# A change to a kernel

A Trainium2 kernel in raw Bass. Each change is traced through the code before it is run; then its result is given, and at the end why.

## The kernel

This version passes the check below. Parts that the changes do not touch are left out, as marked.

~~~python
from contextlib import ExitStack
import concourse.bass as bass
from concourse import mybir
F32 = mybir.dt.float32
BF16 = mybir.dt.bfloat16
F32R = mybir.dt.float32r
I32 = mybir.dt.int32
U32 = mybir.dt.uint32
ALU = mybir.AluOpType
ACT = mybir.ActivationFunctionType
AX_X = mybir.AxisListType.X
P = 128
EPS = 1e-5
MASKED = -1e10
TOP_K = 2
ROW = 2
def flamingo_gated_layer(nc, x, ctx_in, mask, g_xattn, g_ffn, Wq, bq, Wk, bk, Wv, bv, Wfc, bfc,
                         gate_kernel, w0, w1, wo, out):
    B, S, D = x.shape
    K2 = ctx_in.shape[1]
    HD = 16
    H = D // HD
    QT = S // P
    NT = B * QT
    DC = D // P
    E, _, F = w0.shape
# ... lines 27 to 39 stand in the diff
    VW = HD + 1
    T_GROUPS = [(0, 4), (4, 8), (8, CH)]
    REGION = NT + 1
    MOE_T = NT * TOP_K + E - 1
    SPARE = MOE_T - NT * TOP_K
# ... lines 45 to 55 left out
    with ExitStack() as ctx, ExitStack() as attention:
        memory = ctx
        def sb(name, shape, dt=F32):
            return memory.enter_context(nc.sbuf_tensor(name, shape, dt))
# ... lines 60 to 77 left out
        wT = {n: sb(f"{n}T", [P, DC, D]) for n in ("wk", "wq", "wv", "wfc")}
        gate_sb = sb("gate_sb", [P, DC, E])
        bias = sb("bias", [P, 3, DC])
# ... lines 81 to 83 left out
        upper = sb("upper", [P, P], BF16)
        ones = sb("ones", [P, P], BF16)
# ... lines 86 to 90 left out
        own = sb("own", [P, HC])
# ... lines 92 to 105 left out
        xb = sb("xb", [P, 2, QT, D])
        xg = sb("xg", [P, 2, QT, D])
        cb = sb("cb", [K2, 2, D])
        xn = sb("xn", [P, QT, D])
        xnT = sb("xnT", [P, DC, S])
        ctxT = sb("ctxT", [P, DC, K2])
        vparts = sb("vparts", [K2, 3, D], BF16)
        vrest = sb("vrest", [K2, D])
# ... lines 114 to 120 stand in the diff
        prob = sb("prob", [P, 2, CH * P])
        probT = sb("probT", [P, CH, P])
        mx = sb("mx", [P, 2, H])
        neg_mx = sb("neg_mx", [P, 2, H - S_FULL * HB])
        rden = sb("rden", [P, H])
# ... lines 126 to 128 left out
        st1 = sb("st1", [P, QT, 6])
        mv1 = sb("mv1", [P, QT, 2])
# ... lines 131 to 141 left out
        xn2T = sb("xn2T", [P, DC, P])
        logit = sb("logit", [P, E])
# ... lines 144 to 147 left out
        chosen_any = sb("chosen_any", [P, E], BF16)
# ... lines 149 to 152 left out
        pos = sb("pos", [P, E])
        base = sb("base", [P, E])
# ... lines 155 to 165 left out
        tile_i = sb("tile_i", [P, MOE_T], I32)
        tile_f = sb("tile_f", [P, MOE_T])
        past = sb("past", [P, MOE_T, E])
        texp = sb("texp", [P, MOE_T])
        texp2 = sb("texp2", [P, MOE_T])
        tblk = sb("tblk", [P, MOE_T])
        raw = sb("raw", [P, 4, DC, D])
        mask_sb = prob[:].rearrange("p t n -> p (t n)").bitcast(I32)[:, 0:B * K2]
        attention.close()
# ... lines 175 to 185 stand in the diff
        x1_out, pad_out, scattered = [sem("x1_out0"), sem("x1_out1")], sem("pad_out"), [sem(f"scattered{j}") for j in range(4)]
        iota_done, ident_done, dv_const = sem("iota_done"), sem("ident_done"), sem("dv_const")
        wT_ps, wT_sb, tanh_done, valid_done = sem("wT_ps"), sem("wT_sb"), sem("tanh_done"), sem("valid_done")
        stat1, mvar1, eps1, rstd1, xn_done = sem("stat1"), sem("mvar1"), sem("eps1"), sem("rstd1"), sem("xn_done")
        xg_done, kbd_done, mrow_done = sem("xg_done"), sem("kbd_done"), sem("mrow_done")
        ctxT_ps, ctxT_sb, xT_ps, xT_sb = sem("ctxT_ps"), sem("ctxT_sb"), sem("xT_ps"), sem("xT_sb")
        k_ps, k_sb, q_ps, q_sb, v_ps, v_sb = (sem(n) for n in ("k_ps", "k_sb", "q_ps", "q_sb", "v_ps", "v_sb"))
        q_lo, k_raw, k_hi = sem("q_lo"), sem("k_raw"), sem("k_hi")
# ... lines 194 to 196 left out
        s_ps, s_max, s_sub, p_done = sem("s_ps"), sem("s_max"), sem("s_sub"), sem("p_done")
        s_neg, s_heads = sem("s_neg"), sem("s_heads")
        t_ps, t_sb, o_ps, o_rec, o_sb = sem("t_ps"), sem("t_sb"), sem("o_ps"), sem("o_rec"), sem("o_sb")
        oT_ps, oT_sb, y_ps, x1_done = sem("oT_ps"), sem("oT_sb"), sem("y_ps"), sem("x1_done")
        stat2, mvar2, eps2, rstd2, xn2_done = sem("stat2"), sem("mvar2"), sem("eps2"), sem("rstd2"), sem("xn2_done")
        n2T_ps, n2T_sb, g_ps, r_ps = sem("n2T_ps"), sem("n2T_sb"), sem("g_ps"), sem("r_ps")
        l_cp, l_max, l_idx, l_idf, l_oh, l_any, gap_done = (
            sem(n) for n in ("l_cp", "l_max", "l_idx", "l_idf", "l_oh", "l_any", "gap_done"))
        egap_done, w_sum, w_rec, w_one, w_done = (sem(n) for n in ("egap_done", "w_sum", "w_rec", "w_one", "w_done"))
        pos_done, base_done, pick_done, slotf_done, slot_done = (
            sem(n) for n in ("pos_done", "base_done", "pick_done", "slotf_done", "slot_done"))
        row_copy, row_id = sem("row_copy"), sem("row_id")
        passed = {e.engine: sem(f"passed{n}") for n, e in enumerate((nc.sync, nc.gpsimd, nc.vector))}
        tab, tab_done = sem("tab"), sem("tab_done")
# ... lines 211 to 217 stand in the diff
        PEELED = 2
        def batches(eng, body):
            for b in range(PEELED * UNR):
# ... lines 221 to 226 left out
        def tiles(eng, body, n=MOE_T, unroll=4):
# ... lines 228 to 236 left out
        def known(v, least):
            return not isinstance(v, int) or v >= least
        def below(v, end):
            return not isinstance(v, int) or v < end
        def after(eng, *waits):
            for done, v in waits:
                eng.wait_ge(done, v)
            if waits:
                eng.sem_inc(passed[eng.engine], 1)
# ... lines 246 to 252 left out
        def _(sp):
            def load_batch(b, u):
                sp.dma_start(xb[:, u], x_t[b] if isinstance(b, int) else x_t[bass.ds(b, 1)].rearrange("o p t d -> p (o t) d")).then_inc(x_in[u], 16)
                sp.dma_start(cb[:, u], ctx_in[b] if isinstance(b, int) else ctx_in[bass.ds(b, 1)].rearrange("o k d -> k (o d)")).then_inc(ctx_in_s[u], 16)
            sp.dma_start(xb[:, 0], x_t[0]).then_inc(x_in[0], 16)
            sp.dma_start(cb[:, 0], ctx_in[0]).then_inc(ctx_in_s[0], 16)
            for n, w in enumerate((Wk, Wq, Wv, Wfc)):
# ... lines 260 to 265 stand in the diff
            for s in range(SPARE):
                t0 = (E * REGION + s) * P
                sp.dma_start(routed[t0:t0 + P, :], pad_rows[:]).then_inc(pad_out, 16)
            def load_piece(q):
                for n, w in enumerate((w0, w1)):
                    rows_ = w.rearrange("e k f -> (e k) f")
                    sp.dma_start(w_raw[:, n], rows_[bass.ds(q * P, P), :]).then_inc(raw_w, 16)
                rows_ = wo.rearrange("e k d -> (e k) d")
                src = rows_[bass.ds(q * 2 * P, 2 * P), :].rearrange("(o p) d -> p o d", o=2)
                sp.dma_start(w_raw[:, 2].rearrange("p (o d) -> p o d", o=2), src).then_inc(raw_w, 16)
            def store_piece(q):
                sp.wait_ge(w_lo, FR * (q + 1))
                dst = split_w[q] if isinstance(q, int) else split_w[bass.ds(q, 1)].rearrange("o p n -> p (o n)")
                sp.dma_start(dst, w_part[:].rearrange("p s r f -> p (s r f)").bitcast(F32)).then_inc(split_out, 16)
            def fetch_part(q, part):
                if q or part:
                    sp.wait_ge(w_in, 16 * (2 * q + part))
                sp.dma_start(w_all[:, q, part].rearrange("p r f -> p (r f)").bitcast(F32), split_w[q][:, part * QW:(part + 1) * QW]).then_inc(w_in, 16)
            load_piece(0)
            def store_x1(i, slot_):
                sp.wait_ge(x1_done, i + 1)
                dst = out[i * P:(i + 1) * P, :] if isinstance(i, int) else out[bass.ds(i * P, P), :]
                sp.dma_start(dst, x1[:, slot_]).then_inc(x1_out[slot_], 16)
            def batch(b, u, n):
# ... lines 290 to 300 left out
                if early:
                    sp.wait_ge(split_out, 16 * (LOOPS - 1))
# ... lines 303 to 312 left out
            sp.wait_ge(pad_out, 16 * (1 + E + SPARE))
            for done in x1_out:
                sp.wait_ge(done, 16 * B)
            for done in (*scattered, tab_done):
                sp.wait_ge(done, 32 * NT // 4 if done is not tab_done else 1)
            for done in et_in:
                sp.wait_ge(done, 16)
            sp.wait_ge(split_out, 16 * NQ)
# ... lines 321 to 324 left out
        def _(gp):
# ... lines 326 to 329 left out
            gp.iota(head_i[:], [[P, CH], [-K2, H]], base=0, channel_multiplier=1).then_inc(iota_done, 1)
            gp.iota(own_i[:], [[-HD, HC]], base=0, channel_multiplier=1).then_inc(iota_done, 1)
            gp.iota(token_i[:], [[P, NT]], base=0, channel_multiplier=1).then_inc(iota_done, 1)
            gp.iota(expert_i[:], [[0, 2], [1, E]], base=0, channel_multiplier=0).then_inc(iota_done, 1)
            gp.iota(tile_i[:], [[1, MOE_T]], base=0, channel_multiplier=0).then_inc(iota_done, 1)
            gp.iota(pad_i[:], [[0, 1]], base=NT * P, channel_multiplier=1).then_inc(iota_done, 1)
            gp.memset(upper[:], 1.0).then_inc(iota_done, 1)
            gp.wait_ge(iota_done, N_IOTA)
            gp.affine_select(out=upper[:], in_=upper[:], compare_op=ALU.is_gt, fill=0.0, base=0,
                             pattern=[[1, P]], channel_multiplier=-1).then_inc(ident_done, 1)
            def rstd_1(b):
                after(gp, (mvar1, QT * (b + 1)))
                gp.tensor_scalar(ve1[:], mv1[:, :, 1], EPS, 1.0, ALU.add, ALU.mult).then_inc(eps1, 1)
                gp.tensor_scalar(neg1[:], mv1[:, :, 0], 0.0, -1.0, ALU.add, ALU.mult).then_inc(eps1, 1)
                if known(b, 1):
                    gp.wait_ge(xn_done, QT * b)
                gp.wait_ge(eps1, 2 * (b + 1))
                gp.tensor_tensor(rs1[:], ve1[:], half_neg[:], ALU.pow).then_inc(neg1_done, 1)
# ... lines 348 to 359 stand in the diff
                    gp.wait_ge(x1_done, QT * (b - 1))
                for t in range(QT):
                    gp.tensor_tensor(xg[:, u, t], xb[:, u, t], bfc_rows[:], ALU.add).then_inc(xg_done, 1)
# ... lines 363 to 368 left out
            def rstd_2(i):
                after(gp, (mvar2, i + 1))
                gp.tensor_scalar(ve2[:], mv2[:, 1:2], EPS, 1.0, ALU.add, ALU.mult).then_inc(eps2, 1)
                gp.tensor_scalar(neg2[:], mv2[:, 0:1], 0.0, -1.0, ALU.add, ALU.mult).then_inc(eps2, 1)
# ... lines 373 to 377 left out
                gp.tensor_tensor(shift2[:], neg2[:], rs2[:], ALU.mult).then_inc(rstd2, 1)
            def number_rows(i, u4):
                after(gp, (xn2_done, i + 1))
                gp.tensor_copy(rows[:, u4, :, D], token_id[:, bass.ds(i, 1)].to_broadcast([P, TOP_K])).then_inc(row_id, 1)
            def weigh(i, u4):
                after(gp, (egap_done, i + 1))
                gp.tensor_scalar(wsum[:], egap[:], 1.0, 1.0, ALU.add, ALU.mult).then_inc(w_sum, 1)
# ... lines 385 to 387 left out
                gp.tensor_tensor(rows[:, u4, 0, D + 1:D + 2], wrec[:], tanhg[:, 1:2], ALU.mult).then_inc(w_one, 1)
                gp.wait_ge(w_one, i + 1)
                gp.tensor_tensor(rows[:, u4, 1, D + 1:D + 2], rows[:, u4, 0, D + 1:D + 2], egap[:], ALU.mult).then_inc(w_done, 1)
# ... lines 391 to 398 left out
            def batch(b, u, n):
                more, more2 = below(b, B - 1), below(b, B - 2)
# ... lines 401 to 432 left out
            def load_rows(t, u):
                if known(t, 2):
                    after(gp, (etT_ps, t - 1), (eid_done, 2 * (t - 1)))
                r = gp.value_load(tblk_i[0:1, bass.ds(t, 1)], min_val=0, max_val=E * REGION + SPARE - 1)
                gp.dma_start(et[:, u % 2], routed[bass.ds(r * P, P), :]).then_inc(et_in[u % 2], 16)
            def add_rows(t, u):
                after(gp, (ey_done, t + 1), (eid_done, 2 * (t + 1)), *([(added, 16 * t)] if known(t, 1) else []))
                gp.indirect_dma_start(out=out, out_offset=bass.IndirectOffsetOnAxis(ap=eid[:, u:u + 1], axis=0),
                                      in_=ey[:, u % 2, :], in_offset=None, compute_op=ALU.add).then_inc(added, 16)
# ... lines 442 to 444 left out
            gp.wait_ge(pad_out, 16 * (1 + E + SPARE))
            for done in scattered:
                gp.wait_ge(done, 32 * NT // 4)
# ... lines 448 to 457 stand in the diff
            gp.wait_ge(added, 16 * MOE_T)
        @block.scalar
        def _(act):
            act.dma_start(mask_sb, mask.rearrange("b k -> (b k)").rearrange("(o n) -> o n", o=1).to_broadcast([P, B * K2])).then_inc(mask_in, 16)
            act.dma_start(gates[:, 0:1], gx.to_broadcast([P, 1])).then_inc(gates_in, 16)
# ... lines 463 to 476 stand in the diff
                if known(b, 1):
                    act.wait_ge(v_nat, b)
                act.copy(ctxT[:].rearrange("p c k -> p (c k)"), psK[:, 0:DC * K2]).then_inc(ctxT_sb, 1)
            def norm_1(b, u):
# ... lines 481 to 483 left out
                for t in range(QT):
                    act.activation(xn[:, t], xb[:, u, t], ACT.Identity, bias=shift1[:, t:t + 1], scale=rs1[:, t:t + 1]).then_inc(xn_done, 1)
            def x_evac(b):
                act.wait_ge(xT_ps, b + 1)
                act.copy(xnT[:].rearrange("p c s -> p (c s)"), psA[:]).then_inc(xT_sb, 1)
            def q_evac(b, u):
                act.wait_ge(q_ps, b + 1)
                for a in range(DC):
                    act.activation(qT[:, u, 0, a], psA[:, a * S:(a + 1) * S], ACT.Identity, bias=bias[:, 0, a:a + 1]).then_inc(q_sb, 1)
            def t_evac(i, g):
# ... lines 494 to 497 left out
                act.copy(probT[:, c0:c1].rearrange("p c q -> p (c q)"), psT[:, 0:(c1 - c0) * P]).then_inc(t_sb, 1)
            def exp_scores(i, t):
                act.wait_ge(s_neg, i + 1)
                for j, h in enumerate(range(S_FULL * HB, H)):
                    act.activation(prob[:, t, h * K2:(h + 1) * K2], psS[:, S_FULL, j * K2:(j + 1) * K2], ACT.Exp,
                                   bias=neg_mx[:, t, j:j + 1], scale=scale).then_inc(s_heads, 1)
                act.wait_ge(s_sub, i + 1)
                shifted = prob[:, t, 0:S_FULL * HB * K2]
                act.activation(shifted, shifted, ACT.Exp, scale=scale).then_inc(p_done, 1)
            def norm_2(i, t, u4, n):
                act.wait_ge(rstd2, i + 1)
                if known(n, 1):
                    act.wait_ge(scattered[u4], 32 * n)
                act.activation(rows[:, u4, 0, 0:D], x1[:, t], ACT.Identity, bias=shift2[:], scale=rs2[:]).then_inc(xn2_done, 1)
# ... lines 512 to 522 stand in the diff
                    act.wait_ge(w_done, i)
                act.activation(egap[:], gap[:], ACT.Exp).then_inc(egap_done, 1)
            def o_evac(i):
                act.wait_ge(oT_ps, i + 1)
                for c in range(DC):
                    act.activation(onT[:, c], psY[:, c * P:(c + 1) * P], ACT.Identity, bias=bias[:, 2, c:c + 1]).then_inc(oT_sb, 1)
            def split_high(q, r):
# ... lines 530 to 532 left out
                act.copy(w_part[:, 0, r], w_raw[:, r]).then_inc(w_hi, 1)
            def copy_row(i, u4):
                act.wait_ge(xn2_done, i + 1)
                act.copy(rows[:, u4, 1, 0:D], rows[:, u4, 0, 0:D]).then_inc(row_copy, 1)
            def v_first(b):
                act.wait_ge(v_nat, b + 1)
                act.copy(vparts[:, 0], psA[0:K2, 0:D]).then_inc(v_part, 1)
# ... lines 540 to 549 left out
            def batch(b, u, n):
                more, more2 = below(b, B - 1), below(b, B - 2)
                for t in range(QT):
# ... lines 553 to 562 left out
                    if t == 1 and more2:
# ... lines 564 to 566 left out
                    if known(i, 2):
                        n2_evac(i - 2)
                    if t == 0 or more:
# ... lines 570 to 576 stand in the diff
                        x_evac(b + 2)
                    if t == 0 and more:
                        v_first(b + 1)
                    if t == 0 or more:
                        t_evac(i + 1, 0)
                    if t == 0 and more2:
                        ctx_evac(b + 2)
            batches(act, batch)
            o_evac(NT - 1)
            exp_gap(NT - 3)
# ... lines 587 to 598 stand in the diff
                act.wait_ge(etT_ps, t + 1)
                act.copy(etT[:, u % 2, 0].rearrange("p c q -> p (c q)"), psG[:, 0:D]).then_inc(etT_hi, 1)
            def silu(t, u):
# ... lines 602 to 604 left out
                act.activation(hs[:], banks4[:, u % 2], ACT.Silu).then_inc(hs_done, 1)
            def g_evac(t):
# ... lines 607 to 609 left out
                act.copy(hgT[:, 0].rearrange("p c q -> p (c q)"), psT[:]).then_inc(hgT_hi, 1)
            def y_evac(t, u):
# ... lines 612 to 614 left out
                act.activation(ey[:, u % 2], psB[:, 0:D], ACT.Copy, scale=ewt[:, u:u + 1]).then_inc(ey_done, 1)
# ... lines 616 to 625 left out
            g_evac(MOE_T - 1)
            y_evac(MOE_T - 1, (MOE_T - 1) % 4)
        @block.vector
        def _(dve):
            dve.memset(half_neg[:], -0.5).then_inc(half_done, 1)
            dve.memset(pad_rows[:, 0:D], 0.0).then_inc(dv_const, 1)
# ... lines 632 to 638 stand in the diff
                if known(b, 1):
                    dve.wait_ge(rstd1, b)
                for t in range(QT):
                    dve.bn_stats(st1[:, t], xb[:, u, t]).then_inc(stat1, 1)
                after(dve, (stat1, QT * (b + 1)))
                for t in range(QT):
# ... lines 645 to 648 left out
            dve.tensor_copy(pad_rows[:, D:D + 1], pad_i[:]).then_inc(valid_done, 1)
            dve.tensor_copy(token_id[:], token_i[:]).then_inc(valid_done, 1)
            dve.tensor_copy(expert_f[:], expert_i[:]).then_inc(valid_done, 1)
            dve.tensor_copy(tile_f[:], tile_i[:]).then_inc(valid_done, 1)
            dve.tensor_copy(head_f[:], head_i[:]).then_inc(valid_done, 1)
            dve.tensor_copy(own_f[:], own_i[:]).then_inc(valid_done, 1)
            dve.wait_ge(valid_done, 11)
            dve.tensor_scalar(head_lt[:], head_f[:], K2 - 0.5, None, ALU.is_lt).then_inc(valid_done, 1)
            dve.tensor_scalar(own_lt[:], own_f[:], HD - 0.5, None, ALU.is_lt).then_inc(valid_done, 1)
            dve.tensor_scalar(region0[:], expert_f[:, 0], float(REGION * P), None, ALU.mult).then_inc(valid_done, 1)
            dve.tensor_scalar(base[:], expert_f[:, 0], float(REGION * P), None, ALU.mult).then_inc(valid_done, 1)
            dve.wait_ge(valid_done, 15)
# ... lines 661 to 669 stand in the diff
            dve.tensor_scalar(valid[:], mask_sb, 0, None, ALU.not_equal).then_inc(valid_done, 1)
            dve.tensor_scalar(masked[:], mask_sb, 0, MASKED / scale, ALU.is_equal, ALU.mult).then_inc(valid_done, 1)
# ... lines 672 to 682 stand in the diff
            def q_low(b, u):
                dve.wait_ge(q_sb, DC * (b + 1))
                for a in range(DC):
                    biased_low(qT[:, u, 1, a], psA[:, a * S:(a + 1) * S], bias[:, 0, a:a + 1], qT[:, u, 0, a]).then_inc(q_lo, 1)
# ... lines 687 to 693 stand in the diff
            def k_split(b, part):
                dve.wait_ge(k_raw, DC * (b + 1))
                if part == 0:
                    dve.tensor_copy(kT2[:, 0], kT[:]).then_inc(k_hi, 1)
                else:
                    dve.wait_ge(k_hi, b + 1)
                    dve.tensor_tensor(kT2[:, 1], kT[:], kT2[:, 0].bitcast(F32), ALU.subtract).then_inc(k_sb, 1)
            def v_split(b, part):
                if part == 0:
                    dve.wait_ge(v_part, 3 * b + 1)
                    dve.tensor_tensor(vrest[:], psA[0:K2, 0:D], vparts[:, 0], ALU.subtract).then_inc(v_rest, 1)
# ... lines 705 to 710 left out
            def v_evac(b, u):
                dve.wait_ge(v_ps, b + 1)
                dve.tensor_tensor(vbd[:, u, :, :, 0:HD].rearrange("p c h d -> p (c h) d"),
                                  psA[:, 0:CH * 3 * HD].rearrange("p (n d) -> p n d", d=HD),
                                  head_of[:].rearrange("p c (h o) -> p (c h) o", o=1).to_broadcast([P, CH * 3, HD]), ALU.mult).then_inc(v_sb, 1)
            split = S_FULL * HB
# ... lines 717 to 729 stand in the diff
                                  ALU.subtract).then_inc(s_sub, 1)
            def o_norm(i):
                dve.wait_ge(o_ps, i + 1)
                ov = psB[:, 0:H * VW].rearrange("p (h d) -> p h d", d=VW)
                dve.reciprocal(rden[:], ov[:, :, HD]).then_inc(o_rec, 1)
                dve.wait_ge(o_rec, i + 1)
                dve.tensor_tensor(on[:].rearrange("p (h d) -> p h d", d=HD), ov[:, :, 0:HD],
                                  rden[:].rearrange("p (h o) -> p h o", o=1).to_broadcast([P, H, HD]), ALU.mult).then_inc(o_sb, 1)
            def residual_1(i, u, t, b):
                dve.wait_ge(y_ps, i + 1)
                dve.wait_ge(xg_done, QT * (b + 1))
# ... lines 741 to 744 left out
                dve.scalar_tensor_tensor(out=x1[:, t], in0=psY, scalar=tanhg[:, 0:1], in1=xg[:, u, t], op0=ALU.mult, op1=ALU.add).then_inc(x1_done, 1)
                dve.wait_ge(x1_done, i + 1)
# ... lines 747 to 752 stand in the diff
                after(dve, (l_max, i + 1))
                dve.max_index(topi[:], top[:], logit[:]).then_inc(l_idx, 1)
# ... lines 755 to 757 left out
                dve.wait_ge(l_idx, i + 1)
                dve.tensor_copy(topf[:], topi[:, 0:TOP_K]).then_inc(l_idf, 1)
                dve.wait_ge(l_idf, i + 1)
                dve.tensor_tensor(chosen[:], expert_f[:], topf[:].rearrange("p (k o) -> p k o", o=1).to_broadcast([P, TOP_K, E]), ALU.is_equal).then_inc(l_oh, 1)
                dve.wait_ge(l_oh, i + 1)
                dve.tensor_tensor(chosen_any[:], chosen[:, 0], chosen[:, 1], ALU.add).then_inc(l_any, 1)
# ... lines 764 to 773 stand in the diff
                dve.tensor_reduce(slotf[:], picked[:], AX_X, ALU.add).then_inc(slotf_done, 1)
                dve.wait_ge(slotf_done, i + 1)
                dve.tensor_copy(slot[:, u4], slotf[:]).then_inc(slot_done, 1)
                dve.wait_ge(base_done, i + 1)
            k_evac(0)
            k_split(0, 0)
            k_split(0, 1)
            q_low(0, 0)
# ... lines 782 to 790 stand in the diff
            k_split(1, 1)
            def batch(b, u, n):
                more, more2 = below(b, B - 1), below(b, B - 2)
                for t in range(QT):
                    i = b * QT + t
                    u4 = u * QT + t
                    keys = t == 0 and known(b, 1) and more
                    softmax = t == 0 or more
                    placed = known(i, 3)
                    if keys:
                        k_evac(b + 1)
# ... lines 802 to 822 stand in the diff
                        s_shift(i + 1, 1 - t)
                    if t == 0 and more:
                        q_low(b + 1, 1 - u)
                    if t == 0 and more2:
                        stats_1(b + 2, u, n + 1)
# ... lines 828 to 836 stand in the diff
            batches(dve, batch)
            free_rows(NT - 3, 0)
# ... lines 839 to 848 stand in the diff
            place(NT - 1, 3)
            steps = [0]
# ... lines 851 to 854 left out
            step(dve.tensor_copy(base_i[:], base[:]))
            step(dve.tensor_tensor(cnt_f[:], base[:], region0[:], ALU.subtract))
            step(dve.tensor_scalar(cnt_f[:], cnt_f[:], float(P - 1), None, ALU.add))
# ... lines 858 to 872 left out
            def glu(t, u):
                dve.wait_ge(h1_ps, t + 1)
                dve.wait_ge(hs_done, t + 1)
                dve.tensor_tensor(hs[:], banks4[:, 2 + u % 2], hs[:], ALU.mult).then_inc(hg_done, 1)
# ... lines 877 to 898 left out
        def _(pe):
# ... lines 900 to 906 left out
            PARTS = ((0, 0), (0, 1), (1, 0))
            def ctx_T(b, u, n):
                pe.wait_ge(ctx_in_s[u], 16 * (n + 1))
                if known(b, 1):
                    pe.wait_ge(k_raw, DC * b)
# ... lines 912 to 914 left out
            def keys(b):
                pe.wait_ge(ctxT_sb, b + 1)
# ... lines 917 to 920 left out
            def x_T(b):
                pe.wait_ge(xn_done, QT * (b + 1))
# ... lines 923 to 934 left out
            def values(b):
                pe.wait_ge(q_lo, DC * (b + 1))
                for c in range(DC):
                    m = pe.matmul(psA[0:K2, 0:D], ctxT[:, c], wT["wv"][:, c], start=(c == 0), stop=(c == DC - 1))
                m.then_inc(v_nat, 1)
            def flatten_values(b):
                pe.wait_ge(v_part, 3 * (b + 1))
                for j in range(CH):
                    s = P * j % K2
                    h = first_head[j]
                    for n in range(3):
                        m = pe.matmul(psA[:, j * 3 * HD:(j + 1) * 3 * HD], pick_key[:, s:s + P], vparts[:, n, h * HD:(h + 3) * HD], start=(n == 0), stop=(n == 2))
# ... lines 947 to 966 stand in the diff
                    pe.wait_ge(p_done, i + 1)
                if known(3 * i + g, 1):
# ... lines 969 to 972 left out
            def attend(i, u, b, g):
                pe.wait_ge(t_sb, 3 * i + g + 1)
                if g == 0:
                    pe.wait_ge(v_sb, b + 1)
                    if known(i, 1):
                        pe.wait_ge(o_sb, i)
                for c in range(*T_GROUPS[g]):
                    h = first_head[c]
                    m = pe.matmul(psB[:, h * VW:(h + 3) * VW], probT[:, c], vbd[:, u, c].rearrange("p h d -> p (h d)"),
                                  start=(c == 0), stop=(c == CH - 1), skip_group_check=True)
                if g == 2:
                    m.then_inc(o_ps, 1)
            def o_T(i):
                pe.wait_ge(o_sb, i + 1)
                if known(i, 1):
                    pe.wait_ge(x1_done, i)
                for c in range(DC):
                    m = pe.transpose(psY[:, c * P:(c + 1) * P], on[:, c * P:(c + 1) * P], ident[:])
# ... lines 991 to 1015 stand in the diff
            keys(0)
            queries(0, 0)
            queries(0, 1)
            values(0)
# ... lines 1020 to 1024 left out
            keys(1)
# ... lines 1026 to 1028 left out
            def batch(b, u, n):
                more, more2 = below(b, B - 1), below(b, B - 2)
                for t in range(QT):
                    i = b * QT + t
                    u4 = u * QT + t
# ... lines 1034 to 1085 stand in the diff
            def e_T(t, u, h):
                pe.wait_ge(et_in[u % 2], 16 * (h + 1))
                if known(t, 1):
                    pe.wait_ge(etT_lo, t)
                for c in range(DC):
                    m = pe.transpose(psG[:, c * P:(c + 1) * P], et[:, u % 2, c * P:(c + 1) * P], ident[:])
                m.then_inc(etT_ps, 1)
            w_of = w_all[:].rearrange("p (e c) s r f -> p e (c s r f)", c=DC)
            def weight(e, c, part, run, first=0, n=F):
# ... lines 1095 to 1157 left out
def kernel(**inputs):
# ... lines 1159 to 1168 left out
    B, S, D = inputs["x"].shape
# ... lines 1170 to 1173 left out
~~~

## The check

Each version is built for the chip and then run in the instruction-level simulator with its race detector on. The run must end, and the outputs must be finite and agree with the reference within bounds. A version can fail by a data race, a semaphore race, a deadlock, NaN or inf, wrong values, a read of memory that it has not written, or a refusal by the build. The simulator fills memory that was never written with NaN and refuses most reads of bytes that still belong to an earlier tile. The race detector takes semaphore waits and drains, with what follows from them, as order. Queue order serves between TensorE's matmuls and transposes, except in the row-tile case below; on another engine it does not order a compute instruction's write after an earlier compute instruction's read, whatever the distance. It also counts as data races, when nothing orders them, two engines on one PSUM bank and 32-partition quadrant, reads included; two matmuls from different row tiles of one tiling mode into one bank and quadrant; and two Pool instructions in which different Q7 cores both read or both write the same 16 partitions, the cores being counted from each operand's start partition. A wait on an engine's compute instruction covers its earlier compute instructions. Most reads of SBUF or PSUM bytes last written under another tensor's name are refused, padding included.

## Change 1, to the kernel above

~~~diff
--- before.py
+++ after.py
@@ -27,13 +27,15 @@
     FC = F // P
     scale = float(HD) ** -0.5
     assert QT == 2 and DC == 2 and B % 4 == 0
-    HB = 512 // K2
     HC = P // HD
-    S_BANKS = [(n, h, min(HB, H - h)) for n, h in enumerate(range(0, H, HB))]
-    S_PIECES = [(n, c, max(h, c * HC), min(h + k, (c + 1) * HC)) for n, h, k in S_BANKS for c in range(DC)
-                if max(h, c * HC) < min(h + k, (c + 1) * HC)]
-    S_FULL = H // HB
-    assert len(S_BANKS) == 3 and S_FULL == 2
+    ROWS = 32
+    HP = ROWS // HD
+    RG = P // ROWS
+    HB = HP * DC
+    S_BANKS = [(n, h, HB) for n, h in enumerate(range(0, H, HB))]
+    S_FULL = RG - 1
+    PAIR = HP * K2
+    assert len(S_BANKS) == RG == 4 and HB * K2 <= 512
     HK = H * K2
     CH = -(-HK // P)
     first_head = [min(P * c // K2, H - 3) for c in range(CH)]
@@ -114,7 +116,8 @@
         qT = sb("qT", [P, 2, 2, DC, S], F32R)
         kT = sb("kT", [P, DC, K2])
         kT2 = sb("kT2", [P, 2, DC, K2], F32R)
-        kbd = sb("kbd", [P, 2, 2, DC, HC, K2], F32R)
+        kbd = sb("kbd", [P, 2, 2, DC, HP, K2], F32R)
+        own2 = sb("own2", [P, HP])
         share = sb("share", [P, P], BF16)
         mrow = sb("mrow", [P, 2, K2], BF16)
         vbd = sb("vbd", [P, 2, CH, 3, VW])
@@ -175,11 +178,14 @@
         memory = ctx
         w_all = sb("w_all", [P, NQ, 2, FR, F], F32R)
         banks4 = ps("banks4", [P, 4, 512])
-        psS, psK, psY = banks4[:, 0:3], banks4[:, 3], banks4[:, 3, D:2 * D]
+        psS = banks4
         psT = ps("psT", [P, 512])
         psG = ps("psG", [P, 512])
         psA = ps("psA", [P, 512])
         psB = ps("psB", [P, 512])
+        psK, psL, psR = psB[:, H * VW:H * VW + DC * K2], psB[:, 440:440 + E], psB[:, 448:448 + 2 * E]
+        psY = psG[:, D:2 * D]
+        assert H * VW + DC * K2 <= 440 and E == 8
         raw_in, const_in, mask_in, gates_in = sem("raw_in"), sem("const_in"), sem("mask_in"), sem("gates_in")
         raw_w, w_lo, w_hi, split_out, w_in = sem("raw_w"), sem("w_lo"), sem("w_hi"), sem("split_out"), sem("w_in")
         gate_in, x_in, ctx_in_s = sem("gate_in"), [sem("x_in0"), sem("x_in1")], [sem("ctx_in0"), sem("ctx_in1")]
@@ -211,7 +217,7 @@
         et_in, etT_ps, etT_hi, etT_lo, h0_ps, h1_ps = [sem("et_in0"), sem("et_in1")], sem("etT_ps"), sem("etT_hi"), sem("etT_lo"), sem("h0_ps"), sem("h1_ps")
         hs_done, hg_done, hgT_ps, hgT_hi, hgT_lo, ey_ps, ey_done, eid_done, added = (
             sem(n) for n in ("hs_done", "hg_done", "hgT_ps", "hgT_hi", "hgT_lo", "ey_ps", "ey_done", "eid_done", "added"))
-        CONST_LOADS = 1 + 3 * 2
+        CONST_LOADS = 1 + 2 * DC * RG + DC
         N_IOTA = 8
         UNR = 2
         LOOPS = B // UNR
@@ -260,6 +266,12 @@
                 sp.dma_start(raw[:, n], w.rearrange("(c p) d -> p c d", p=P)).then_inc(raw_in, 16)
             load_batch(1, 1)
             sp.dma_start(gate_sb[:], gate_kernel.rearrange("(c p) e -> p c e", p=P)).then_inc(gate_in, 16)
+            with nc.allow_non_contiguous_dma(reason="biases, one word a partition"):
+                for n, v in enumerate((bk, bq)):
+                    for c in range(DC):
+                        for j in range(RG):
+                            h = (j * DC + c) * ROWS
+                            sp.dma_start(bias[j * ROWS:(j + 1) * ROWS, 1 - n, c:c + 1], v[h:h + ROWS].rearrange("(q o) -> q o", o=1)).then_inc(const_in, 16)
             sp.wait_ge(dv_const, 1)
             sp.dma_start(out[NT * P:NT * P + P, :], pad_rows[:, 0:D]).then_inc(pad_out, 16)
             sp.wait_ge(dv_const, 2)
@@ -348,12 +360,12 @@
                 gp.wait_ge(neg1_done, b + 1)
                 gp.tensor_tensor(shift1[:], neg1[:], rs1[:], ALU.mult).then_inc(rstd1, 1)
             def spread_keys(b, u):
-                after(gp, *([(s_ps, QT * (b - 1))] if known(b, 2) else []))
+                after(gp, *([(s_ps, RG * QT * (b - 1))] if known(b, 2) else []))
                 gp.tensor_copy(mrow[:, u], masked[:, bass.ds(b * K2, K2)]).then_inc(mrow_done, 1)
                 gp.wait_ge(k_sb, b + 1)
-                for a, c in ((a, c) for a in range(2) for c in range(DC)):
-                    gp.tensor_tensor(kbd[:, u, a, c], kT2[:, a, c].bitcast(F32).rearrange("p (o k) -> p o k", o=1).to_broadcast([P, HC, K2]),
-                                     own[:].rearrange("p (h o) -> p h o", o=1).to_broadcast([P, HC, K2]), ALU.mult).then_inc(kbd_done, 1)
+                for a in range(2):
+                    gp.tensor_tensor(kbd[:, u, a], kT2[:, a].bitcast(F32).rearrange("p c (o k) -> p c o k", o=1).to_broadcast([P, DC, HP, K2]),
+                                     own2[:].rearrange("p (o s l) -> p o s l", o=1, l=1).to_broadcast([P, DC, HP, K2]), ALU.mult).then_inc(kbd_done, 1)
             def residual(b, u, n):
                 gp.wait_ge(x_in[u], 16 * (n + 1))
                 if known(b, 2):
@@ -448,10 +460,10 @@
             load_rows(0, 0)
             load_rows(1, 1)
             def tile(t, u, q):
+                if below(t, MOE_T - 2):
+                    load_rows(t + 2, u + 2)
                 if known(t, 2):
                     add_rows(t - 2, (u - 2) % 4)
-                if below(t, MOE_T - 2):
-                    load_rows(t + 2, u + 2)
             tiles(gp, tile)
             for t in range(MOE_T - 2, MOE_T):
                 add_rows(t, t % 4)
@@ -463,14 +475,19 @@
             act.dma_start(gates[:, 1:2], gf.to_broadcast([P, 1])).then_inc(gates_in, 16)
             act.dma_start(bfc_rows[:], bfc.rearrange("(o d) -> o d", o=1).to_broadcast([P, D])).then_inc(const_in, 16)
             with nc.allow_non_contiguous_dma(reason="biases, one word a partition"):
-                for n, v in enumerate((bq, bk, bv)):
-                    for a in range(DC):
-                        act.dma_start(bias[:, n, a:a + 1], v[a * P:(a + 1) * P].rearrange("(q o) -> q o", o=1)).then_inc(const_in, 16)
+                for a in range(DC):
+                    act.dma_start(bias[:, 2, a:a + 1], bv[a * P:(a + 1) * P].rearrange("(q o) -> q o", o=1)).then_inc(const_in, 16)
             act.wait_ge(gates_in, 32)
             act.activation(tanhg[:], gates[:], ACT.Tanh).then_inc(tanh_done, 1)
             for n, name in enumerate(wT):
                 act.wait_ge(wT_ps, n + 1)
-                act.copy(wT[name][:].rearrange("p c d -> p (c d)"), banks4[:, n]).then_inc(wT_sb, 1)
+                if name in ("wk", "wq"):
+                    for c in range(DC):
+                        m = act.copy(wT[name][:, c].rearrange("p (c j q) -> p j c q", c=DC, j=RG),
+                                     banks4[:, n, c * D:(c + 1) * D].rearrange("p (j c q) -> p j c q", c=DC, j=RG))
+                    m.then_inc(wT_sb, 1)
+                else:
+                    act.copy(wT[name][:].rearrange("p c d -> p (c d)"), banks4[:, n]).then_inc(wT_sb, 1)
             act.wait_ge(const_in, 16 * CONST_LOADS)
             def ctx_evac(b):
                 act.wait_ge(ctxT_ps, b + 1)
@@ -512,11 +529,6 @@
             def n2_evac(i):
                 act.wait_ge(n2T_ps, i + 1)
                 act.copy(xn2T[:].rearrange("p c q -> p (c q)"), psG[:, 0:D]).then_inc(n2T_sb, 1)
-            def l_evac(i):
-                act.wait_ge(g_ps, i + 1)
-                if known(i, 1):
-                    act.wait_ge(l_idx, i)
-                act.copy(logit[:], psG[:, D:D + E]).then_inc(l_cp, 1)
             def exp_gap(i):
                 act.wait_ge(gap_done, i + 1)
                 if known(i, 1):
@@ -570,7 +582,6 @@
                         exp_scores(i + 1, 1 - t)
                     if known(i, 2):
                         copy_row(i - 2, (u4 - 2) % 4)
-                        l_evac(i - 2)
                     if u4 >= 4 - FR:
                         split_high(n, u4 - (4 - FR))
                     if t == 1 and more2:
@@ -587,12 +598,10 @@
             norm_2(NT - 2, 0, 2, LOOPS - 1)
             n2_evac(NT - 2)
             copy_row(NT - 2, 2)
-            l_evac(NT - 2)
             exp_gap(NT - 2)
             norm_2(NT - 1, 1, 3, LOOPS - 1)
             n2_evac(NT - 1)
             copy_row(NT - 1, 3)
-            l_evac(NT - 1)
             exp_gap(NT - 1)
             pad_experts(act, range(1, E, 2))
             def e_evac(t, u):
@@ -632,7 +641,7 @@
             dve.memset(pad_rows[:, D + 1:D + 2], 0.0).then_inc(valid_done, 1)
             dve.memset(neg_one[:], -1.0).then_inc(valid_done, 1)
             dve.memset(ones[:], 1.0).then_inc(valid_done, 1)
-            dve.memset(share[:], 1.0 / P).then_inc(valid_done, 1)
+            dve.memset(share[:], 1.0 / ROWS).then_inc(valid_done, 1)
             dve.memset(one_e[:], 1.0).then_inc(valid_done, 1)
             def stats_1(b, u, n):
                 dve.wait_ge(x_in[u], 16 * (n + 1))
@@ -661,9 +670,10 @@
             dve.scalar_tensor_tensor(out=own[:], in0=own_f[:], scalar=-0.5, in1=own_lt[:], op0=ALU.is_gt, op1=ALU.mult).then_inc(valid_done, 1)
             dve.scalar_tensor_tensor(out=head_f[:], in0=head_f[:], scalar=-0.5, in1=head_lt[:], op0=ALU.is_gt, op1=ALU.mult).then_inc(valid_done, 1)
             dve.wait_ge(valid_done, 17)
+            dve.tensor_reduce(own2[:], own[:].rearrange("p (j s) -> p s j", s=HP), AX_X, ALU.add).then_inc(valid_done, 1)
             for c in range(CH):
                 dve.tensor_copy(head_of[:, c], head_f[:, c, first_head[c]:first_head[c] + 3]).then_inc(valid_done, 1)
-            dve.wait_ge(valid_done, 17 + CH)
+            dve.wait_ge(valid_done, 18 + CH)
             for u in range(2):
                 dve.tensor_copy(vbd[:, u, :, :, HD], head_of[:]).then_inc(valid_done, 1)
             dve.wait_ge(mask_in, 16)
@@ -672,11 +682,11 @@
             dve.wait_ge(const_in, 16 * CONST_LOADS)
             dve.wait_ge(tanh_done, 1)
             dve.tensor_scalar(bfc_rows[:], bfc_rows[:], tanhg[:, 0:1], None, ALU.mult).then_inc(valid_done, 1)
-            dve.wait_ge(valid_done, 22 + CH)
+            dve.wait_ge(valid_done, 23 + CH)
             dve.memset(prob[:, :, HK:CH * P], 0.0).then_inc(valid_done, 1)
             dve.wait_ge(ident_done, 2)
             dve.tensor_copy(pick_key[:].rearrange("p (o k) -> p o k", o=3), ident[0:K2, 0:K2].rearrange("p (o k) -> p o k", o=1).to_broadcast([K2, 3, K2])).then_inc(valid_done, 1)
-            dve.wait_ge(valid_done, 24 + CH)
+            dve.wait_ge(valid_done, 25 + CH)
             dve.engine_nop().then_inc(dv_const, 1)
             def biased_low(dst, ps_part, bias_part, high):
                 return dve.scalar_tensor_tensor(out=dst, in0=ps_part, scalar=bias_part, in1=high.bitcast(F32), op0=ALU.add, op1=ALU.subtract)
@@ -687,7 +697,7 @@
             def k_evac(b):
                 dve.wait_ge(k_ps, b + 1)
                 if known(b, 1):
-                    dve.wait_ge(kbd_done, 2 * DC * b)
+                    dve.wait_ge(kbd_done, 2 * b)
                 for a in range(DC):
                     dve.scalar_tensor_tensor(out=kT[:, a], in0=psK[:, a * K2:(a + 1) * K2], scalar=bias[:, 1, a:a + 1],
                                              in1=valid[:, bass.ds(b * K2, K2)], op0=ALU.add, op1=ALU.mult).then_inc(k_raw, 1)
@@ -717,13 +727,14 @@
             S_PARTS = [(psS[:, 0:S_FULL, 0:HB * K2].rearrange("p n (h k) -> p n h k", k=K2), 0, S_FULL, HB),
                        (psS[:, S_FULL:S_FULL + 1, 0:(H - split) * K2].rearrange("p n (h k) -> p n h k", k=K2), split, 1, H - split)]
             def s_largest(i, t, part):
-                dve.wait_ge(s_ps, i + 1)
+                dve.wait_ge(s_ps, RG * (i + 1))
                 sv, h0, n, k = S_PARTS[part]
                 dve.tensor_reduce(mx[:, t, h0:h0 + n * k].rearrange("p (n h) -> p n h", n=n), sv, AX_X, ALU.max).then_inc(s_max, 1)
             def s_negate(i, t):
-                dve.wait_ge(s_max, 2 * (i + 1))
+                dve.wait_ge(s_max, 2 * i + 1)
                 dve.tensor_scalar(neg_mx[:, t], mx[:, t, S_FULL * HB:H], -scale, None, ALU.mult).then_inc(s_neg, 1)
             def s_shift(i, t):
+                dve.wait_ge(s_max, 2 * (i + 1))
                 sv, h0, n, k = S_PARTS[0]
                 dve.tensor_tensor(prob[:, t, h0 * K2:(h0 + n * k) * K2].rearrange("p (n h k) -> p n h k", n=n, k=K2), sv,
                                   mx[:, t, h0:h0 + n * k].rearrange("p (n h o) -> p n h o", n=n, o=1).to_broadcast([P, n, k, K2]),
@@ -747,6 +758,11 @@
                 dve.bn_stats(st2[:], x1[:, t]).then_inc(stat2, 1)
                 after(dve, (stat2, i + 1), *([(rstd2, i)] if known(i, 1) else []))
                 dve.bn_aggr(mv2[:], st2[:]).then_inc(mvar2, 1)
+            def logits(i):
+                dve.wait_ge(g_ps, i + 1)
+                if known(i, 1):
+                    dve.wait_ge(l_idx, i)
+                dve.tensor_copy(logit[:], psL).then_inc(l_cp, 1)
             def choose(i):
                 after(dve, (l_cp, i + 1))
                 dve.max(top[:], logit[:]).then_inc(l_max, 1)
@@ -764,10 +780,10 @@
             def free_rows(i, part):
                 if part == 0:
                     dve.wait_ge(r_ps, i + 1)
-                    dve.tensor_tensor(pos[:], psG[:, D + E:D + 2 * E], base[:], ALU.add).then_inc(pos_done, 1)
+                    dve.tensor_tensor(pos[:], psR[:, 0:E], base[:], ALU.add).then_inc(pos_done, 1)
                 else:
                     dve.wait_ge(pos_done, i + 1)
-                    dve.tensor_tensor(base[:], psG[:, D + 2 * E:D + 3 * E], base[:], ALU.add).then_inc(base_done, 1)
+                    dve.tensor_tensor(base[:], psR[:, E:2 * E], base[:], ALU.add).then_inc(base_done, 1)
             def place(i, u4):
                 dve.tensor_tensor(picked[:], chosen[:], pos[:].rearrange("p (o e) -> p o e", o=1).to_broadcast([P, TOP_K, E]), ALU.mult).then_inc(pick_done, 1)
                 dve.wait_ge(pick_done, i + 1)
@@ -782,9 +798,9 @@
             for part in range(3):
                 v_split(0, part)
             v_evac(0, 0)
-            for part in range(2):
-                s_largest(0, 0, part)
+            s_largest(0, 0, 1)
             s_negate(0, 0)
+            s_largest(0, 0, 0)
             s_shift(0, 0)
             k_evac(1)
             k_split(1, 0)
@@ -802,21 +818,16 @@
                     if t == 1 and more:
                         v_split(b + 1, 0)
                     if softmax:
-                        s_largest(i + 1, 1 - t, 0)
+                        s_largest(i + 1, 1 - t, 1)
                     if keys:
                         k_split(b + 1, 0)
-                    if placed:
-                        free_rows(i - 3, 0)
-                    if softmax:
-                        s_largest(i + 1, 1 - t, 1)
-                    if keys:
-                        k_split(b + 1, 1)
-                    if placed:
-                        free_rows(i - 3, 1)
                     if t == 1 and more:
                         v_split(b + 1, 1)
                     if softmax:
                         s_negate(i + 1, 1 - t)
+                        s_largest(i + 1, 1 - t, 0)
+                    if keys:
+                        k_split(b + 1, 1)
                     if t == 1 and more:
                         v_split(b + 1, 2)
                     if softmax:
@@ -828,9 +839,14 @@
                     o_norm(i)
                     if t == 1 and more:
                         v_evac(b + 1, 1 - u)
+                    if placed:
+                        free_rows(i - 3, 0)
+                        free_rows(i - 3, 1)
+                    if known(i, 2):
+                        logits(i - 2)
                     if known(i, 1):
                         residual_1(i - 1, u if t else 1 - u, 1 - t, b if t else b - 1)
-                    if known(i, 3):
+                    if placed:
                         place(i - 3, (u4 - 3) % 4)
                     if known(i, 2):
                         choose(i - 2)
@@ -839,10 +855,12 @@
             free_rows(NT - 3, 1)
             residual_1(NT - 1, 1, 1, B - 1)
             place(NT - 3, 1)
+            logits(NT - 2)
             choose(NT - 2)
             free_rows(NT - 2, 0)
             free_rows(NT - 2, 1)
             place(NT - 2, 2)
+            logits(NT - 1)
             choose(NT - 1)
             free_rows(NT - 1, 0)
             free_rows(NT - 1, 1)
@@ -947,20 +965,24 @@
                 m.then_inc(v_ps, 1)
             def scores(i, u, t, b):
                 pe.wait_ge(q_lo, DC * (b + 1))
-                pe.wait_ge(kbd_done, 2 * DC * (b + 1))
+                pe.wait_ge(kbd_done, 2 * (b + 1))
                 pe.wait_ge(mrow_done, b + 1)
                 if known(i, 1):
                     pe.wait_ge(s_sub, i)
-                    pe.wait_ge(s_heads, (H - S_FULL * HB) * i)
-                for n, h, k in S_BANKS:
-                    pe.matmul(psS[:, n, 0:k * K2], share[:], mrow[:, u].rearrange("p (o k) -> p o k", o=1).to_broadcast([P, k, K2]),
+                    pe.wait_ge(s_heads, HB * i)
+                for j in range(RG):
+                    r0 = j * ROWS
+                    pe.matmul(psS[:, j, 0:HB * K2], share[r0:r0 + ROWS], mrow[r0:r0 + ROWS, u].rearrange("p (o k) -> p o k", o=1).to_broadcast([ROWS, HB, K2]),
                               start=True, stop=False, skip_group_check=True)
-                for (q_part, k_part), (n, c, h0, h1) in ((part, piece) for part in PARTS for piece in S_PIECES):
-                    first = S_BANKS[n][1]
-                    m = pe.matmul(psS[:, n, (h0 - first) * K2:(h1 - first) * K2], qT[:, u, q_part, c, t * P:(t + 1) * P],
-                                  kbd[:, u, k_part, c, h0 - c * HC:h1 - c * HC].rearrange("p h k -> p (h k)"),
-                                  start=False, stop=True, skip_group_check=True)
-                m.then_inc(s_ps, 1)
+                for q_part, k_part in PARTS:
+                    for c in range(DC):
+                        for j in range(RG):
+                            r0 = j * ROWS
+                            m = pe.matmul(psS[:, j, c * PAIR:(c + 1) * PAIR], qT[r0:r0 + ROWS, u, q_part, c, t * P:(t + 1) * P],
+                                          kbd[r0:r0 + ROWS, u, k_part, c].rearrange("p h k -> p (h k)"),
+                                          start=False, stop=True, skip_group_check=True)
+                            if (q_part, k_part) == PARTS[-1] and c == DC - 1:
+                                m.then_inc(s_ps, 1)
             def prob_T(i, t, g):
                 c0, c1 = T_GROUPS[g]
                 if g == 0:
@@ -991,25 +1013,29 @@
                 m.then_inc(oT_ps, 1)
             def project(i):
                 pe.wait_ge(oT_sb, DC * (i + 1))
+                if known(i, 1):
+                    pe.wait_ge(n2T_sb, i)
                 for c in range(DC):
                     m = pe.matmul(psY, onT[:, c], wT["wfc"][:, c], start=(c == 0), stop=(c == DC - 1))
                 m.then_inc(y_ps, 1)
             def n2_T(i, u4):
                 pe.wait_ge(xn2_done, i + 1)
-                if known(i, 1):
-                    pe.wait_ge(base_done, i)
+                if below(i, NT - 1):
+                    pe.wait_ge(oT_sb, DC * (i + 2))
+                else:
+                    pe.wait_ge(x1_done, NT)
                 for c in range(DC):
                     m = pe.transpose(psG[:, c * P:(c + 1) * P], rows[:, u4, 0, c * P:(c + 1) * P], ident[:])
                 m.then_inc(n2T_ps, 1)
             def gate(i):
                 pe.wait_ge(n2T_sb, i + 1)
                 for c in range(DC):
-                    m = pe.matmul(psG[:, D:D + E], xn2T[:, c], gate_sb[:, c], start=(c == 0), stop=(c == DC - 1))
+                    m = pe.matmul(psL, xn2T[:, c], gate_sb[:, c], start=(c == 0), stop=(c == DC - 1))
                 m.then_inc(g_ps, 1)
             def rank(i):
                 pe.wait_ge(l_any, i + 1)
-                pe.matmul(psG[:, D + E:D + 2 * E], upper[:], chosen_any[:], start=True, stop=True)
-                pe.matmul(psG[:, D + 2 * E:D + 3 * E], ones[:], chosen_any[:], start=True, stop=True).then_inc(r_ps, 1)
+                pe.matmul(psR[:, 0:E], upper[:], chosen_any[:], start=True, stop=True)
+                pe.matmul(psR[:, E:2 * E], ones[:], chosen_any[:], start=True, stop=True).then_inc(r_ps, 1)
             pe.wait_ge(wT_sb, 4)
             ctx_T(0, 0, 0)
             x_T(0)
@@ -1034,52 +1060,55 @@
                     prob_T(i, t, 1)
                     if t == 0 and more:
                         queries(b + 1, 0)
-                    if t == 0:
-                        if more:
-                            pe.wait_ge(k_raw, DC * (b + 2))
-                    elif more2:
-                        pe.wait_ge(ctxT_sb, b + 3)
                     if known(i, 1):
                         o_T(i - 1)
-                    if known(i, 3):
-                        rank(i - 3)
                     if t == 0 and more:
                         queries(b + 1, 1)
+                        pe.wait_ge(k_raw, DC * (b + 2))
+                    if t == 1 and more2:
+                        pe.wait_ge(ctxT_sb, b + 3)
                     attend(i, u, b, 0)
                     prob_T(i, t, 2)
                     attend(i, u, b, 1)
-                    attend(i, u, b, 2)
                     if known(i, 2):
                         n2_T(i - 2, (u4 - 2) % 4)
+                    attend(i, u, b, 2)
+                    if t == 0 and more:
+                        values(b + 1)
                     if t == 1 and more:
                         flatten_values(b + 1)
+                    if known(i, 2):
+                        pe.wait_ge(o_sb, i + 1)
+                        gate(i - 2)
+                    if known(i, 3):
+                        rank(i - 3)
                     if known(i, 1):
                         project(i - 1)
-                    if known(i, 2):
-                        gate(i - 2)
                     if t == 1 and more2:
                         x_T(b + 2)
-                    if t == 0 and more:
-                        values(b + 1)
                     if t == 0 or more:
                         prob_T(i + 1, 1 - t, 0)
                     if more:
                         scores(i + 2, 1 - u, t, b + 1)
                     if more2:
-                        if known(i, 1):
-                            pe.wait_ge(x1_done, i)
+                        pe.wait_ge(o_sb, i + 1)
+                        if known(i, 2):
+                            pe.wait_ge(l_cp, i - 1)
                         if t == 0:
                             ctx_T(b + 2, u, n + 1)
                         else:
                             keys(b + 2)
             batches(pe, batch)
             o_T(NT - 1)
+            pe.wait_ge(l_cp, NT - 2)
             rank(NT - 3)
+            n2_T(NT - 2, 2)
             project(NT - 1)
-            n2_T(NT - 2, 2)
+            pe.wait_ge(base_done, NT - 2)
             gate(NT - 2)
             rank(NT - 2)
             n2_T(NT - 1, 3)
+            pe.wait_ge(base_done, NT - 1)
             gate(NT - 1)
             rank(NT - 1)
             pe.wait_ge(tab_done, 1)
~~~

### Trace

1. Hunks in order.
 - Constants: `ROWS=32, HP=2, RG=4, HB=4`, `S_FULL=3`, `PAIR=2*K2`.
 - `kbd` shrinks, `own2` is new.
 - PSUM: `psS` is all four banks; `psK`, `psL`, `psR` go into `psB`, `psY` into `psG[:, D:2*D]`.
 - `CONST_LOADS`; `bk`, `bq` loads move to SP in 32-partition pieces.
 - Pool: `spread_keys` makes two products; `tile` swaps load and add.
 - ACT: permuted copies of `wk`, `wq`; `l_evac` goes.
 - DVE: `share` 1/32, `own2`, `valid_done` counts, softmax order, `logits`, late `free_rows`.
 - PE: row-tiled `scores`, new waits and order in `project`, `n2_T`, `gate`, `rank`, loop and tail.

2. Sizes. `H=D//HD=16` with `DC=2`, so `D=256`; `H*VW=272`. The old `S_FULL == 2` with three banks limits K2 to 65..85. The new assert needs 272+2*K2 <= 440, so K2 <= 84, and the literal `T_GROUPS` and the three-way `pick_key` fit K2 = 80: 272+160=432. K2 itself is set in the inputs, which are not printed. `psL` 440..447 and `psR` 448..463 are disjoint and inside 512 words. At K2 = 80 a score bank would use 320 words.

3. Does the head permutation agree? The source column is `(j c q)`, the target `c*128+j*32+q`. Chunk c, partition j*32+q therefore holds column (2j+c)*32+q, head 4j+2c+q//16. The bias uses `h = (j * DC + c) * ROWS` onto `bias[j*32.., 1-n, c]`; n=0 is bk in slot 1, n=1 is bq in slot 0, as `k_evac` and `q_evac` read. Scores land at bank j, column `c*PAIR + s*K2`, head 4j+2c+s. `S_PARTS` takes banks 0..2 as heads 0..11 and bank 3 as 12..15. `wv` is not permuted. Consistent.

4. `own2[p,s]` sums `own[p, 2j+s]` over j, which is 1 exactly when (p//16)%2 == s. Within 32 rows that separates the two heads. The mask product sums 32 copies of 1/32. Both broadcast operands are [P,2,2,K2], in SBUF, legal on Pool.

5. Counts. `const_in`: 16 pieces, 2 of bv, 1 of bfc, total 19; 1+16+2=19. SP issues its pieces before `sp.wait_ge(dv_const, 1)`, so DVE's wait cannot hold them back. `valid_done`: 17, own2 plus CH gives 18+CH, then 2+2+1 gives 23+CH, then 2 gives 25+CH. `own` is ready at the wait of 17; Pool reads `own2` after `k_sb`, raised by DVE past its 25+CH wait.

6. Row tiles: can two hit one bank? In `scores` row tile j always writes bank j, share product included. The Trainium skill (TensorE page) admits row positions 0, 32, 64 and 96. Each j increments `s_ps` on its own last product, so 4*(i+1) covers all four tiles. Could scores(i+1) fill the count early? It waits `s_sub` >= i+1, itself behind `s_ps` >= 4(i+1). No. Pool's wait 8*(b-1) covers all of batch b-2 before `kbd` is reused. The bank clear by `start=True` precedes the accumulations in the same row tile.

7. ACT against DVE on `psS`. `s_largest(...,1)` reads bank 3 and raises `s_max` to 2i+1; `s_negate` waits that, and ACT then reads bank 3 on `s_neg`. DVE now reads only banks 0..2, in `s_largest(...,0)` and `s_shift`, which waits 2(i+1). No shared bank. The next scores wait `s_sub` i and `s_heads` 4i; four heads per i.

8. `psG`, iteration i=2. o_T(1) waits `x1_done` 1, so DVE's read of psY by residual_1(0) is over; project(0) wrote earlier on PE. n2_T(0) waits `oT_sb` 4, so o_evac(1) is over. project(1) waits `n2T_sb` 1, so ACT's n2_evac(0) is over. At i=3, o_T(2) waits `x1_done` 2. Could ACT's o_evac sit behind n2_evac and deadlock n2_T? It is absent from the printed lines following `n2_evac(i - 2)`, so it comes earlier in the body. Tail: n2_T(NT-2) waits `oT_sb` 2*NT, project(NT-1) waits `n2T_sb` NT-1, n2_T(NT-1) waits `x1_done` NT. Closed.

9. `psB`, the densest bank. Attend accumulates over three groups; between them stand prob_T and n2_T only, in psT and psG, so no `start` clears its bits midway. gate(i-2) waits `o_sb` i+1, so o_norm's read is over. rank(i-3) directly follows gate(i-2): does DVE's read of `psL` collide with it? DVE runs `free_rows(i-3)` first, which waits `r_ps` i-2, and only then `logits`. At i=2 rank is absent. Closed by that order.

10. Next writer of `psB`. With more2, `ctx_T` or `keys` waits `l_cp` i-1, which covers both reads. Without more2, attend(i+1,0) follows o_T(i), which waits `x1_done` i; residual_1(i-1) stands after `logits(i-2)` on DVE. ctx_evac against attend: at t=1 PE waits `ctxT_sb` b+3. k_evac against attend: at t=0 PE waits `k_raw` DC*(b+2); for b=0 the prologue's k_evac(1) supplies 4. Closed.

11. Tail of `psB`. rank(NT-3) waits `l_cp` NT-2; gate(NT-2) waits `base_done` NT-2; rank(NT-2) waits `l_any` NT-1, after logits; gate(NT-1) waits `base_done` NT-1. DVE runs free_rows(NT-3), residual_1(NT-1), logits(NT-2), choose, free_rows(NT-2) in matching order. ACT's exp_gap(NT-2) before norm_2(NT-1) needs only choose(NT-2), whose inputs do not need norm_2(NT-1). No cycle.

12. What did `l_evac` also order? `xn2T` rewritten by n2_evac(i) after gate(i-1) read it: n2_evac waits `n2T_ps` i+1, and n2_T(i) is queued behind gate(i-1) on PE. `logit` is protected by `l_idx`. `chosen_any`: free_rows(i-3) waits `r_ps` before choose(i-2) rewrites it.

13. Loop progress. gate needs o_norm(i), which needs q_low(b+1) at t=0; both queries precede attend on PE. values(b+1) waits `q_lo` only. v_evac precedes free_rows on DVE, and flatten_values precedes gate on PE. k_split(b+1,1) still precedes what the closing scores need.

14. Pool `tile`: load_rows(t+2) waits `etT_ps` t+1 and `eid_done` 2(t+1), and add_rows(t-2) now follows. Does e_T(t) or eid(t) need add_rows(t-2)? `ey` has two slots, so only y_evac(t) does, and that comes after `ewt` of tile t. `eid` is indexed by four slots, so its reuse needs add_rows(t-4), issued at tile t-2. The writer's own waits are left out; nothing printed makes a cycle.

15. No fault was found. The riskiest new access is DVE's `logits` and `free_rows` reads in `psB` beside PE's gate, rank and ctx_T; `free_rows` standing before `logits`, with `pe.wait_ge(l_cp, i - 1)`, closes it. The remaining risk lies in left-out lines. The forecast is a pass.

Verdict before the run: it passes the check (chance of passing: 82 in 100).

### Result

The version passed the check. It also gave the right result on a Trainium2 chip.

## Why change 1 passed

A near version deadlocked:

~~~text
DeadlockException: Deadlock detected!
simulate(): machine quiescent with 15 timeline(s) still parked — deadlock:
  Core 0: PE waits for ACT, ACT waits for PE.
  The program has branches, so an instruction said to be still to come may never run.
  Core 0: PE is stuck at I-5670 (Matmult, kernel.py:1019): n2T_sb (Sem176) is 62 and must be >= 63. ACT I-2232 (TensorCopy, kernel.py:531) would add 1, but ACT is stuck at it; 1 more instruction would add to it.
[cut]
~~~

From that version to this one:

~~~diff
--- before.py
+++ after.py
@@ -1021,5 +1021,5 @@
             def n2_T(i, u4):
                 pe.wait_ge(xn2_done, i + 1)
-                if below(i, NT - 2):
+                if below(i, NT - 1):
                     pe.wait_ge(oT_sb, DC * (i + 2))
                 else:
@@ -1103,6 +1103,6 @@
             pe.wait_ge(l_cp, NT - 2)
             rank(NT - 3)
+            n2_T(NT - 2, 2)
             project(NT - 1)
-            n2_T(NT - 2, 2)
             pe.wait_ge(base_done, NT - 2)
             gate(NT - 2)
~~~

The deciding rule comes from the code: a TensorE wait must not need work queued behind it on the same engine.

psY is now `psG[:, D:2*D]`, beside the region that `n2_T` writes and `n2_evac` reads, so `project(i)` gained `pe.wait_ge(n2T_sb, i)`. The last `project(NT - 1)` therefore needs `n2_evac(NT - 2)`, hence `n2_T(NT - 2, 2)`.

The near version issued `project(NT - 1)` first. Its message shows n2T_sb at 62, needing 63. That fits NT = 64 and that call, with ACT waiting at the copy of `n2_evac(62)` for the transpose behind it on PE.

This version issues `n2_T(NT - 2, 2)` first. That is sound only with `below(i, NT - 1)`: i = 62 then waits oT_sb 128, supplied by `o_evac(NT - 1)`, which ACT issues before `norm_2(NT - 2, ...)`. With the near version's bound, i = 62 would wait x1_done 64, whose last increment needs `project(63)` behind it: another cycle, not run. Only i = 63 takes the else branch, after `project(63)`.

In the starting kernel psY lay in banks4 and `project` had no n2T_sb wait, so projecting first was safe there.

The trace in hindsight. The forecast was right. Step 8 came closest, listing the three tail waits on `psG`: oT_sb 2*NT, n2T_sb NT-1, x1_done NT. It closed without saying that `n2_T(NT - 2, 2)` stands before `project(NT - 1)`, one of the two facts that separate the two versions; step 15 ranked the psB reads as riskiest instead. On recount, one word is false: step 11 says that `exp_gap(NT-2)` needs only choose(NT-2), but the printed `act.wait_ge(w_done, i)` also makes it wait for Pool's `weigh(NT-3)`. That waits on `exp_gap(NT-3)`, which ACT issues earlier, so the step's conclusion stands. Step 14 rested on left-out waits of the `eid` and `ey` writers, and step 2 on an unprinted K2. The result settles that neither fails here; the near version's 63 gives NT = 64, so B = 32.

To carry over. When a buffer moves into a bank shared with another pipeline stage and its writer gains a wait on that stage, replay the unrolled tail on the issuing engine: whatever a wait needs from that engine, directly or through a producer on another engine, must be issued earlier there.
